# A change to a kernel

A Trainium2 kernel in raw Bass. Each change is traced through the code before it is run; then its result is given, and at the end why.

## The inputs

From the reference program:

~~~python
kernel_name = 'mk_early_fusion_embed_d1_tok_img768_r4_afc35c'
~~~

The reference program's inputs, by name, type and shape:

~~~text
x: float32 [64, 3, 224, 224]
x_txt: int32 [64, 32]
mask_BS_i1_0: int32 [64, 32]
_lenS: int32 [64]
L0_tok_W: float32 [768, 192]
L0_tok_b: float32 [192]
L0_tok_pos_table: float32 [197, 192]
L0_tok_class_token: float32 [1, 1, 192]
L0_txt_word_emb: float32 [30522, 192]
L0_txt_pos_emb: float32 [128, 192]
L0_txt_type_emb: float32 [2, 192]
L0_txt_ln_gamma: float32 [192]
L0_txt_ln_beta: float32 [192]
L0_attn_w1: float32 [16, 3]
L0_attn_b1: float32 [16]
L0_attn_w2: float32 [16, 16]
L0_attn_b2: float32 [16]
L0_attn_w3: float32 [192, 16]
L0_attn_b3: float32 [192]
L0_attn_freq: float32 [16]
L0_attn_deltas_abs: float32 [192]
L0_attn_bias: float32 [192]
L0_ffn_router_w: float32 [192, 4]
L0_ffn_router_b: float32 [4]
L0_ffn_w1: float32 [4, 192, 192]
L0_ffn_b1: float32 [4, 192]
L0_ffn_w2: float32 [4, 192, 192]
L0_ffn_b2: float32 [4, 192]
~~~

## The kernel

This version passes the check below. Parts that the changes do not touch are left out, as marked.

~~~python
import concourse.bass as bass
from concourse import mybir
F32 = mybir.dt.float32
F16 = mybir.dt.float16
I32 = mybir.dt.int32
U32 = mybir.dt.uint32
ALU = mybir.AluOpType
ACT = mybir.ActivationFunctionType
AX = mybir.AxisListType.X
B = 64
D = 192
NPATCH = 196
KC = 6
TXT = 32
L = 1 + NPATCH + TXT
NQ = 2 * B
CLS = L - 1 - 128
RW = D + 4
MEAN, RSTD, ROWID, NMR = D, D + 1, D + 2, D + 3
PAIRS = B // 2
# ... lines 21 to 29 left out
RT = 32
RG = NQ // RT
XS, WS = 16.0, 256.0
US, GS = 1024.0, 512.0
KS = 1.0 / 16
CONV_OUT = 1.0 / (KS * US * 2 * L)
CONV_BIAS = KS * 2 * L
# ... lines 37 to 43 left out
LN_EPS, TXT_EPS = 1e-5, 1e-12
# ... lines 45 to 48 left out
def build(nc, a):
    import contextlib
    ctx = contextlib.ExitStack()
    with ctx:
        def sb(name, shape, dt):
            return ctx.enter_context(nc.sbuf_tensor(name, shape, dt))
        def sem(name):
            return ctx.enter_context(nc.semaphore(name))
# ... lines 57 to 60 left out
        h = sb("h", [128, NQ, RW], F32)
        ARENA = 104576
        arena = sb("arena", [128, ARENA // 4], F32)
        top = [0]
        def carve(shape, dt):
            n = 1
            for s in shape:
                n *= s
            size = (n * (2 if dt == F16 else 4) + 31) // 32 * 8
            v = arena[:, top[0]:top[0] + size]
            top[0] += size
            assert top[0] * 4 <= ARENA, (top[0] * 4, shape)
            if dt != F32:
                v = v.bitcast(dt)
            v = v[:, 0:n]
            if len(shape) == 2:
                v = v.rearrange("p (a b) -> p a b", b=shape[1])
            elif len(shape) == 3:
                v = v.rearrange("p (a b c) -> p a b c", b=shape[1], c=shape[2])
            elif len(shape) == 4:
                v = v.rearrange("p (a b c d) -> p a b c d", b=shape[1], c=shape[2], d=shape[3])
            return v
        xin = carve([4, KC, 384], F32)
# ... lines 84 to 87 left out
        posb = carve([6, D], F32)
        lout = carve([2, D], F32)
        tokb = lout[:, 0, :]
        uclh = carve([2, D], F16)
        idsp = carve([16], I32)
        lenp = carve([16], I32)
        tmask = carve([3, 16], F32)
# ... lines 95 to 105 stand in the diff
        fused = [0]
        def slot(width):
            fused[0] += width
            assert fused[0] <= 28 * RW
            return filter_mem[:, fused[0] - width:fused[0]]
        zt, tgrid, ang, red, sin1, sin2 = (slot(L) for _ in range(6))
        cdec = slot(2 * L)
        tap = slot(2 * L).rearrange("p (a b) -> p a b", b=L)
        taphl = slot(2 * KP).bitcast(F16).rearrange("p (a b c) -> p a b c", a=2, b=2)
        fw1, fw2, fw3, fb = slot(16), slot(16), slot(D), slot(4)
        cb = slot(6).rearrange("p (a b) -> p a b", b=3)
        top[0] = 0
# ... lines 118 to 124 stand in the diff
        zthi = carve([4, 2, 2, 128], F16)
        ztlo = carve([4, 2, 2, 128], F16)
        rwraw = carve([2, E4], F32)
        rwhi = carve([2, E4], F16)
        rwlo = carve([2, E4], F16)
        logit = carve([RT, E4], F32)
        prob = carve([RT, E4], F32)
        pick = carve([RT, E4], F32)
        onehot = carve([RT, E4], F16)
        rank = carve([RT, E4], F32)
        rmax = carve([RT], F32)
        rsum = carve([RT], F32)
        run = carve([2, E4], F32)
        destf = carve([RT], F32)
        tabf = carve([4, SLOTS], F32)
        table = carve([2, SLOTS], I32)
        rstats = carve([RT, 6], F32)
        rnmr = carve([RT], F32)
# ... lines 143 to 159 left out
        mean = sb("mean", [128, NQ], F32)
        rstd = sb("rstd", [128, NQ], F32)
        s1 = sb("s1", [128, NQ], F32)
        s2 = sb("s2", [128, NQ], F32)
        dest = sb("dest", [128, NQ], I32)
        rowid = sb("rowid", [128, NQ], I32)
# ... lines 166 to 173 left out
        psum = [ctx.enter_context(nc.psum_tensor(f"bank{i}", [128, 512], F32)) for i in range(8)]
        s32, s32v, tgt, spart = small[:, 0:32], small[:, 32:64], small[:, 64:66], small[:, 66:67]
        vmask, rbias, pickw, regbase, piota = small[:, 67:68], small[:, 68:72], small[:, 72:76], small[:, 76:80], small[:, 80:81]
# ... lines 177 to 182 stand in the diff
        act_chain = sem("act_chain")
        ask = sem("ask")
        pe_filter = sem("pe_filter")
        dve_filter = sem("dve_filter")
        v = sem("vector_chain")
# ... lines 188 to 192 left out
        text_mat, text_mm, text_norm, text_affine, gb_in = (sem("text_mat"), sem("text_mm"), sem("text_norm"),
                                                            sem("text_affine"), sem("gb_in"))
# ... lines 195 to 197 left out
        h_in = sem("h_in")
        cls_split, urow_in = sem("cls_split"), sem("urow_in")
        zeroed = sem("zeroed")
        stat2 = sem("stat2")
        a_done = sem("a_done")
        u_centre, u_norm, u_norm_act, u_hi, u_lo = sem("u_centre"), sem("u_norm"), sem("u_norm_act"), sem("u_hi"), sem("u_lo")
# ... lines 204 to 219 left out
                                                         sem("fin_done"))
        t1_done, l1_done, t2_done, l2_done = sem("t1_done"), sem("l1_done"), sem("t2_done"), sem("l2_done")
        hi1_done, act_done, hi2_done = sem("hi1_done"), sem("act_done"), sem("hi2_done")
# ... lines 223 to 228 stand in the diff
        def bank3(i, n, m):
            return psum[i][:, 0:n * m].rearrange("p (a b) -> p a b", b=m)
        @block.sync
        def _(sp):
# ... lines 233 to 247 stand in the diff
            sp.dma_start(trow[0:E4, :], a["trows"]).then_inc(text_in, 16)
            def refill(lo, hi):
                with sp.Fori(lo, hi) as i:
                    for k in range(4):
                        sp.wait_ge(x_hi, 4 * i + k + 1)
                        sp.wait_ge(x_lo, 4 * i + k + 1)
                        sp.dma_start(xin[:, k, :, :], a["xt"][ds(4 * i + k + 3, 1)].rearrange("a p k t -> (a p) k t")).then_inc(x_in[k], 16)
            refill(0, 3)
            sp.wait_ge(dve_filter, 2)
            for half in range(2):
# ... lines 258 to 262 left out
                sp.dma_start(tap0_dram[half * 96:half * 96 + 96].unsqueeze(1), tap[0:96, half, 0:1]).then_inc(taps_out, 16)
            sp.wait_ge(taps_out, 16 * 8)
            sp.dma_start(ucls[0:1, 2, :], tap0_dram.unsqueeze(0)).then_inc(tap0_in, 16)
            sp.wait_ge(cls_sum, 1)
            sp.wait_ge(rows_clear, 1)
            sp.dma_start(h[CLS:CLS + 1, B:NQ, 0:D], ucls[0:1, 0:1, :].to_broadcast([1, B, D])).then_inc(h_in, 16)
            sp.wait_ge(proj_out, 1)
            for n in range(4):
                sp.dma_start(h[64 + n:65 + n, B:NQ, 0:D],
                             lout[64 * (n % 2):64 * (n % 2) + 64, n // 2, :]).then_inc(h_in, 16)
            refill(3, 5)
            sp.wait_ge(text_mm, 16)
            sp.dma_start(amat[:, 0:2 * D], a["gb"]).then_inc(gb_in, 16)
# ... lines 276 to 278 left out
            sp.dma_start(urow[0:1, :], uclh[0:1, 0, :]).then_inc(urow_in, 16)
            sp.dma_start(urow[1:2, :], uclh[0:1, 0, :]).then_inc(urow_in, 16)
            sp.dma_start(urow[2:3, :], uclh[0:1, 1, :]).then_inc(urow_in, 16)
            refill(6, 7)
            sp.wait_ge(x_hi, 29)
            sp.wait_ge(x_lo, 29)
            sp.dma_start(xin[:, 0, :, :], a["xt"][31]).then_inc(x_in[0], 16)
            sp.wait_ge(text_affine, 1)
# ... lines 287 to 293 stand in the diff
                if g >= 4:
                    sp.wait_ge(conv, g - 3)
                src = bass.AP(taps_dram.tensor, g * CG * 2 * KP + 128, [[COPY - 64, 2], [-1, 64], [1, RUN]])
# ... lines 297 to 303 left out
            sp.dma_start(h[CLS:CLS + 1, B:NQ, 0:D], ucls[0:1, 3:4, :].to_broadcast([1, B, D])).then_inc(cls_in, 16)
# ... lines 305 to 310 left out
            sp.wait_ge(scattered, 16 * (NQ + E4))
            sp.wait_ge(table_out, 1)
            def load_rows(s, k):
                for t in range(2):
                    start = sp.value_load(table[0:1, 0, ds(2 * s + t, 1)], min_val=0, max_val=DUMMY)
                    sp.dma_start(row[:, k, t, 0:RW], sorted_dram[ds(start, 128), :]).then_inc(row_in[k], 16)
            for s in range(RING):
                load_rows(s, s)
            with sp.Fori(0, STEPS // RING - 1) as i:
# ... lines 320 to 322 left out
        @block.gpsimd
        def _(pool):
            pool.memset(h[96:128, B:NQ, 0:D], 0.0).then_inc(rows_clear, 1)
# ... lines 326 to 332 stand in the diff
                    ap=idsp[:, k:k + 1].bitcast(U32), axis=0)).then_inc(gathered, 16)
            links = [0]
            def link(ins):
                links[0] += 1
                ins.then_inc(pchain, 1)
                pool.wait_ge(pchain, links[0])
# ... lines 339 to 344 left out
            link(pool.tensor_copy(amat, lenrep))
            link(pool.tensor_copy(coef[0:4], coefi[0:4]))
            link(pool.tensor_tensor(amat.rearrange("p (a b) -> p a b", b=32), amat.rearrange("p (a b) -> p a b", b=32),
                                    s32.unsqueeze(1).to_broadcast([128, 64, 32]), ALU.subtract))
            link(pool.tensor_scalar(amat, amat, 6.0, 0.2, ALU.is_equal, ALU.mult))
            link(pool.tensor_tensor(coef[0:4].rearrange("p (a b) -> p a b", b=32), coef[0:4].rearrange("p (a b) -> p a b", b=32),
                                    s32v[0:4].unsqueeze(1).to_broadcast([4, 64, 32]), ALU.subtract))
            link(pool.tensor_scalar(coef[0:4], coef[0:4], tgt[0:4, 0:1], tgt[0:4, 1:2], ALU.max, ALU.is_equal))
            a3 = amat.rearrange("p (a b) -> p a b", b=128)
            link(pool.tensor_tensor(a3, a3, tmask[:, 2, :].unsqueeze(2).to_broadcast([128, 16, 128]), ALU.mult))
            link(pool.tensor_tensor(a3, a3, blk.unsqueeze(1).to_broadcast([128, 16, 128]), ALU.mult))
            for k in range(16):
                link(pool.tensor_scalar(diag, ident[:, :], tmask[:, 1, k:k + 1], None, ALU.mult))
                link(pool.tensor_tensor(a3[:, k, :], a3[:, k, :], diag, ALU.add))
            pool.sem_inc(text_mat, 1)
            pool.wait_ge(text_norm, 1)
            pool.wait_ge(gb_in, 16)
            gam = amat[:, 0:D].unsqueeze(1).to_broadcast([128, 16, D])
# ... lines 363 to 369 stand in the diff
            for g in range(RG):
                pool.wait_ge(routed, g + 1)
                for q in range(RT * g, RT * g + RT):
# ... lines 373 to 387 left out
            with pool.Fori(0, STEPS // RING) as i:
                for k in range(RING):
                    store_rows(RING * i + k, k)
            for k in range(RING):
# ... lines 392 to 398 stand in the diff
            def pixels(n, k, turn):
                act.wait_ge(x_in[k], 16 * turn)
                act.activation(xhi[:, k % 2], xin[:, k], ACT.Copy, scale=XS).then_inc(x_hi, 1)
                act.wait_ge(proj, n)
            def steps(lo, hi):
                with act.Fori(lo, hi) as i:
# ... lines 405 to 408 left out
            act.wait_ge(ask, 1)
            act.activation(sin1[0:16], red[0:16], ACT.Sin).then_inc(act_chain, 1)
            steps(1, 2)
            act.wait_ge(ask, 3)
            act.activation(sin2[0:16], red[0:16], ACT.Sin).then_inc(act_chain, 1)
            act.activation(cdec[0:96, 0:L], tgrid[0:96], ACT.Exp, scale=cb[0:96, 0, 1:2]).then_inc(act_chain, 1)
            act.activation(cdec[0:96, L:2 * L], tgrid[0:96], ACT.Exp, scale=cb[0:96, 1, 1:2]).then_inc(act_chain, 1)
            steps(2, 3)
            act.wait_ge(ask, 4)
            act.activation(clsm[0:1, 2:3], clsm[0:1, 1:2], ACT.Sqrt).then_inc(act_chain, 1)
            steps(3, 5)
            act.wait_ge(ask, 5)
# ... lines 421 to 459 stand in the diff
                        act.wait_ge(z_t, g * (RT // 2) + t - 3)
                    act.activation(ztok[:, t % 4, 0, :], h[:, ds(RT * g + 2 * t, 1), 0:D].rearrange("p a c -> p (a c)"),
                                   ACT.Identity, scale=rstd[:, 2 * t:2 * t + 1], bias=rnmr[:, 2 * t:2 * t + 1]).then_inc(zn_act, 1)
# ... lines 463 to 465 left out
                for t in range(RT // 2):
                    if t + 2 < RT // 2:
                        znorm(t + 2)
                    act.wait_ge(z_t, g * (RT // 2) + t + 1)
                    if t >= 4:
# ... lines 471 to 477 stand in the diff
                act.activation(xthi[0:HC, k % 2], psum[k % 2][0:HC, :].rearrange("p (a b c) -> p a b c", a=2, b=2),
                               ACT.Copy, scale=US).then_inc(hi1_done, 1)
            def gelu(n, k):
                act.wait_ge(l1_done, n + 1)
                act.activation(act1[:, k % 2], bank3(2 + k % 2, 2, D), ACT.Gelu, scale=1 / (US * WS)).then_inc(act_done, 1)
            def hi2(n, k):
                act.wait_ge(t2_done, n + 1)
                act.activation(gthi[0:HC, k % 2], psum[4 + k % 2][0:HC, :].rearrange("p (a b c) -> p a b c", a=2, b=2),
                               ACT.Copy, scale=GS).then_inc(hi2_done, 1)
            def norm(n, k, use):
# ... lines 488 to 491 left out
                act.activation(x2[:, k % 4, 0, :], row[:, k, 0, 0:D], ACT.Identity, scale=row[:, k, 0, RSTD:RSTD + 1],
                               bias=row[:, k, 0, NMR:NMR + 1]).then_inc(x2_act, 1)
            def step(n, k, it):
                inside = it is not None
# ... lines 496 to 513 left out
            with act.Fori(0, STEPS // RING - 2) as i:
                for k in range(RING):
                    step(RING * i + k + RING, k, i)
            for n in range(STEPS - RING, STEPS + 2):
# ... lines 518 to 525 stand in the diff
                    o = psum[4 + k // 2][:, (k % 2) * D:(k % 2) * D + D]
                    pe.matmul(o, amat[:, kk * 128:kk * 128 + 128], we[:, kk, :], start=True, stop=False)
                    pe.matmul(o, coef[0:E4, kk * 128:kk * 128 + 128], trow[0:E4, :], start=False, stop=True).then_inc(text_mm, 1)
            pe.wait_ge(w_split, 1)
            def project(k, o, t):
                xh, xl = xhi[:, k % 2, :, t * 128:t * 128 + 128], xlo[:, k % 2, :, t * 128:t * 128 + 128]
                for c in range(KC):
                    pe.matmul(o, xh[:, c, :], whi[:, c, :], start=(c == 0), stop=False)
                    pe.matmul(o, xh[:, c, :], wlo[:, c, :], start=False, stop=False)
                    mm = pe.matmul(o, xl[:, c, :], whi[:, c, :], start=False, stop=(c == KC - 1))
                return mm
            pe.wait_ge(x_hi, 1)
            pe.wait_ge(x_lo, 1)
# ... lines 539 to 544 stand in the diff
                        n = 4 * i + k + 1
                        pe.wait_ge(x_hi, n + 1)
                        pe.wait_ge(x_lo, n + 1)
                        bank = 2 * ((k + 1) % 2)
                        project(k + 1, psum[bank][:, 0:D], 0)
                        project(k + 1, psum[bank][:, D:2 * D], 1)
                        project(k + 1, psum[bank + 1][:, 0:D], 2).then_inc(proj, 1)
                        pe.wait_ge(proj_out, n)
            steps(0, 1)
            pe.wait_ge(act_chain, 2)
            pe.matmul(psum[4][0:16, 0:L], fw2[0:16, :], sin1[0:16, :], start=True, stop=True).then_inc(pe_filter, 1)
            steps(1, 2)
            pe.wait_ge(act_chain, 3)
            for half in range(2):
                pe.matmul(psum[5 + half][0:96, 0:L], fw3[0:16, half * 96:half * 96 + 96], sin2[0:16, :],
                          start=True, stop=True).then_inc(pe_filter, 1)
# ... lines 561 to 569 left out
            pe.wait_ge(urow_in, 48)
            pe.wait_ge(proj_out, 33)
            for third in range(3):
                pe.wait_ge(u_lo, 16 * (third + 1))
                with pe.Fori(0, 4) as i:
                    for e in range(4):
                        pe.wait_ge(toep_in[e], 48 * (i + 4 * third + 1))
                        pe.wait_ge(conv_free, 4 * i + 16 * third + e + 1)
                        for c in range(CG):
# ... lines 579 to 581 left out
                            uh = uhi[:, third % 2, ds(ch, 1), :].rearrange("p a q -> p (a q)")
                            ul = ulo[:, third % 2, ds(ch, 1), :].rearrange("p a q -> p (a q)")
                            uh0 = uhi[:, third % 2, ds(ch, 1), 0:B].rearrange("p a q -> p (a q)")
                            ul0 = ulo[:, third % 2, ds(ch, 1), 0:B].rearrange("p a q -> p (a q)")
                            uc = urow[:, ds(64 * third + ch, 1)].to_broadcast([128, B])
                            o = psum[e][:, c * 128:c * 128 + 128]
                            o0, o1 = psum[e][:, c * 128:c * 128 + B], psum[e][:, c * 128 + B:c * 128 + 128]
# ... lines 589 to 601 left out
            PT = RT // 2
            with pe.Fori(0, RG) as g:
                for t in range(PT + 2):
                    if t < PT:
# ... lines 606 to 610 left out
                        for tile in range(2):
                            for c in range(2):
                                mm = pe.transpose(psum[ZB[t % 4]][0:HC, (2 * tile + c) * 128:(2 * tile + c) * 128 + 128],
# ... lines 614 to 631 left out
                pe.matmul(psum[3][:, E4 * RT:2 * E4 * RT], onesm, picks, start=True, stop=True).then_inc(z_rank, 1)
# ... lines 633 to 646 left out
            def layer(es, hi, lo, wh, wl, bank, s_done):
                for tile, e2 in enumerate(es):
                    o = psum[bank][:, tile * D:tile * D + D]
                    for c in range(2):
# ... lines 651 to 655 left out
                        mm = pe.matmul(o, lo[0:K, tile, c], w_h, start=False, stop=(c == 1))
                mm.then_inc(s_done, 1)
            def step(n, k, it, es, n1, n2):
                inside = it is not None
# ... lines 660 to 693 left out
            with pe.Fori(0, STEPS // RING - 2) as i:
# ... lines 695 to 702 left out
        def _(dve):
            count = [0]
            def link(ins):
                count[0] += 1
                ins.then_inc(v, 1)
                dve.wait_ge(v, count[0])
            def variance(chain, st, var, mu, tmp, eps):
                st2 = [st[:, :, i] for i in range(6)]
                chain(dve.tensor_tensor(mu, st2[1], st2[4], ALU.add))
                chain(dve.tensor_scalar(mu, mu, 0.5, None, ALU.mult))
                chain(dve.tensor_tensor(var, st2[1], st2[4], ALU.subtract))
                chain(dve.scalar_tensor_tensor(out=var, in0=var, scalar=0.25, in1=var, op0=ALU.mult, op1=ALU.mult))
                chain(dve.tensor_tensor(tmp, st2[2], st2[5], ALU.add))
                chain(dve.scalar_tensor_tensor(out=var, in0=tmp, scalar=1.0 / D, in1=var, op0=ALU.mult, op1=ALU.add))
                dve.tensor_scalar(var, var, eps, None, ALU.add).then_inc(ask, 1)
            def invert(chain, var, tmp, inv, answered):
                dve.wait_ge(act_chain, answered)
                chain(dve.reciprocal(inv, tmp))
                for _ in range(2):
                    chain(dve.tensor_tensor(tmp, inv, inv, ALU.mult))
                    chain(dve.tensor_tensor(tmp, tmp, var, ALU.mult))
                    chain(dve.tensor_scalar(tmp, tmp, -0.5, 1.5, ALU.mult, ALU.add))
                    chain(dve.tensor_tensor(inv, inv, tmp, ALU.mult))
# ... lines 726 to 735 stand in the diff
                                       ALU.add, ALU.mult))
                link(dve.tensor_scalar(red[0:16], ang[0:16], 1 / (2 * PI), MAGIC, ALU.mult, ALU.add))
                link(dve.tensor_scalar(red[0:16], red[0:16], -MAGIC, None, ALU.add))
                for part in (PI2A, PI2B, PI2C):
                    link(dve.scalar_tensor_tensor(out=ang[0:16], in0=red[0:16], scalar=-part, in1=ang[0:16],
                                                  op0=ALU.mult, op1=ALU.add))
                dve.tensor_scalar(red[0:16], ang[0:16], 3.1415925, -3.1415925, ALU.min, ALU.max).then_inc(ask, 1)
            c0, cu, ck, cp = (ucls[0:1, i, :] for i in range(4))
            def taps():
                dve.wait_ge(act_chain, 5)
                dve.wait_ge(pe_filter, 4)
                for half in range(2):
                    t = tap[0:96, half, :]
                    link(dve.scalar_tensor_tensor(out=t, in0=psum[5 + half][0:96, 0:L], scalar=cb[0:96, half, 0:1],
                                                  in1=cdec[0:96, half * L:half * L + L], op0=ALU.add, op1=ALU.mult))
                    link(dve.tensor_scalar(t, t, KS, None, ALU.mult))
                    link(dve.tensor_tensor(t[:, 0:1], t[:, 0:1], cb[0:96, half, 2:3], ALU.add))
                    link(dve.tensor_copy(taphl[0:96, half, 0, 128:128 + L], t))
                    dve.tensor_tensor(taphl[0:96, half, 1, 128:128 + L], t, taphl[0:96, half, 0, 128:128 + L],
                                      ALU.subtract).then_inc(dve_filter, 1)
                dve.wait_ge(dve_filter, 2)
                dve.tensor_tensor(c0, c0, cp, ALU.add).then_inc(cls_sum, 1)
                dve.wait_ge(cls_sum, 1)
                link(dve.bn_stats(cls6[0:1, 0:6], c0))
                variance(link, cls6[0:1, 0:6].unsqueeze(1), clsm[0:1, 1:2], clsm[0:1, 0:1], clsm[0:1, 2:3], LN_EPS)
            def class_token():
                invert(link, clsm[0:1, 1:2], clsm[0:1, 2:3], clsm[0:1, 3:4], 6)
                link(dve.tensor_scalar(cu, c0, clsm[0:1, 0:1], clsm[0:1, 3:4], ALU.subtract, ALU.mult))
                link(dve.tensor_scalar(uclh[0:1, 0, :], cu, US, None, ALU.mult))
                dve.scalar_tensor_tensor(out=uclh[0:1, 1, :], in0=cu, scalar=US, in1=uclh[0:1, 0, :], op0=ALU.mult,
# ... lines 766 to 768 left out
                dve.scalar_tensor_tensor(out=cp, in0=ck, scalar=CONV_OUT * US, in1=c0, op0=ALU.mult, op1=ALU.add).then_inc(cls_out, 1)
            def text_rows(half):
                for k in range(4):
                    dve.wait_ge(text_mm, 8 * half + 2 * k + 2)
                    dve.tensor_tensor(we[:, 8 * half + 2 * k:8 * half + 2 * k + 2, :], bank3(4 + k, 2, D),
                                      posb[:, 5:6, :].to_broadcast([128, 2, D]), ALU.add).then_inc(text_out, 1)
            def text_variance():
                dve.wait_ge(text_out, 8)
                for k in range(16):
                    ins = dve.bn_stats(tstats[:, k, :], we[:, k, :])
                link(ins)
                variance(link, tstats, s1[:, 0:16], mean[:, 0:16], s2[:, 0:16], TXT_EPS)
            def text_normalise():
                invert(link, s1[:, 0:16], s2[:, 0:16], rstd[:, 0:16], 7)
# ... lines 783 to 789 stand in the diff
                dve.wait_ge(x_hi, n + 1)
                dve.scalar_tensor_tensor(out=xlo[:, slot % 2, :, 0:width], in0=xin[:, slot, :, 0:width], scalar=XS,
                                         in1=xhi[:, slot % 2, :, 0:width], op0=ALU.mult, op1=ALU.subtract).then_inc(x_lo, 1)
            def tokens(n, k):
                dve.wait_ge(proj, n + 1)
                b = 2 * (n - 1)
                o0, o1 = bank3(2 * (k % 2), 2, D), psum[2 * (k % 2) + 1][:, 0:D]
                dve.scalar_tensor_tensor(out=h[:, ds(b, 2), 0:D], in0=o0, scalar=SC, in1=posb[:, 0:2, :],
                                         op0=ALU.mult, op1=ALU.add)
                dve.scalar_tensor_tensor(out=h[0:64, ds(b + B, 1), 0:D].rearrange("p a c -> p (a c)"), in0=o1[0:64],
                                         scalar=SC, in1=posb[0:64, 2, :], op0=ALU.mult, op1=ALU.add)
                dve.scalar_tensor_tensor(out=h[0:64, ds(b + B + 1, 1), 0:D].rearrange("p a c -> p (a c)"), in0=o1[64:128],
                                         scalar=SC, in1=posb[64:128, 2, :], op0=ALU.mult, op1=ALU.add).then_inc(proj_out, 1)
                dve.wait_ge(proj_out, n + 1)
                for t in range(2):
                    ins = dve.bn_stats(stats[:, ds(b + t, 1), :].rearrange("p a c -> p (a c)"),
                                       h[:, ds(b + t, 1), 0:D].rearrange("p a c -> p (a c)"))
# ... lines 807 to 815 stand in the diff
                        n = 4 * i + k + 1
                        dve.wait_ge(proj, n)
                        second(n + 1, (k + 2) % 4, i + (2 if k >= 2 else 1), 384)
                        tokens(n, k + 1)
            steps(0, 1)
            sine_argument(1)
            link(dve.memset(taphl[0:96].rearrange("p a b c -> p (a b c)").bitcast(F32), 0.0))
            link(dve.tensor_scalar(cb[0:96, :, 1], cb[0:96, :, 1], -1.0, None, ALU.mult))
            dve.tensor_scalar(cb[0:96, :, 2], cb[0:96, :, 2], CONV_BIAS, None, ALU.mult).then_inc(ask, 1)
            dve.wait_ge(ask, 3)
# ... lines 826 to 836 left out
            text_normalise()
            steps(6, 7)
            for n in range(29, 33):
# ... lines 840 to 860 stand in the diff
                dve.tensor_tensor(utmp[:, k], h[:, q, 64 * third:64 * third + 64], mean[:, q].unsqueeze(2).to_broadcast(w),
                                  ALU.subtract).then_inc(u_centre, 1)
# ... lines 863 to 869 stand in the diff
                lo = ulo[:, third % 2, :, q].rearrange("p c q -> p q c")
                dve.tensor_tensor(lo, utmp[:, k], hi, ALU.subtract).then_inc(u_lo, 1)
            def add_channels(third, i, j):
                dve.wait_ge(conv, 16 * third + 4 * i + j + 1)
                hc = h[:, :, ds(64 * third + 16 * i + 4 * j, 4)].rearrange("p q c -> p c q")
# ... lines 875 to 895 stand in the diff
                    add_channels(2, i, j)
            dve.wait_ge(conv_free, 4 + CONV_STEPS)
            dve.wait_ge(conv, CONV_STEPS)
# ... lines 899 to 908 left out
            link(dve.tensor_copy(hrow, rowid[:, :].unsqueeze(2)))
            PER, PT = 40, RT // 2
            with dve.Fori(0, RG) as g:
                n1 = [0]
                def chain(ins):
                    n1[0] += 1
                    ins.then_inc(v1, 1)
                    dve.wait_ge(v1, g * PER + n1[0])
                q0 = RT * g
                for t in range(RT):
# ... lines 919 to 925 stand in the diff
                dve.tensor_copy(h[:, ds(q0, RT), NMR:NMR + 1], rnmr.unsqueeze(2)).then_inc(z_stat, 1)
                def znorm(t):
                    if t >= 4:
                        dve.wait_ge(z_t, g * PT + t - 3)
                    dve.tensor_scalar(ztok[:, t % 4, 1, :], h[:, ds(q0 + 2 * t + 1, 1), 0:D].rearrange("p a c -> p (a c)"),
                                      mean[:, 2 * t + 1:2 * t + 2], rstd[:, 2 * t + 1:2 * t + 2], ALU.subtract,
# ... lines 932 to 934 left out
                for t in range(PT):
# ... lines 936 to 940 left out
                    dve.scalar_tensor_tensor(out=flat(ztlo[0:HC, t % 4]), in0=psum[ZB[t % 4]][0:HC, :],
                                             scalar=US, in1=flat(zthi[0:HC, t % 4]), op0=ALU.mult, op1=ALU.subtract).then_inc(z_lo, 1)
                dve.wait_ge(z_log, g * PT + PT)
                w = [128, RT, E4]
                chain(dve.scalar_tensor_tensor(out=logit, in0=bank3(2, RT, E4), scalar=1 / (US * WS),
                                               in1=rbias.unsqueeze(1).to_broadcast(w), op0=ALU.mult, op1=ALU.add))
                chain(dve.tensor_reduce(rmax, logit, AX, ALU.max))
                dve.tensor_tensor(logit, logit, rmax.unsqueeze(2).to_broadcast(w), ALU.subtract).then_inc(ask, 1)
                dve.wait_ge(z_exp, g + 1)
                chain(dve.tensor_reduce(rsum, prob, AX, ALU.add))
                chain(dve.reciprocal(rsum, rsum))
                chain(dve.tensor_tensor(prob, prob, rsum.unsqueeze(2).to_broadcast(w), ALU.mult))
                chain(dve.tensor_reduce(rmax, prob, AX, ALU.max))
                chain(dve.tensor_tensor(pick, prob, rmax.unsqueeze(2).to_broadcast(w), ALU.is_equal))
                chain(dve.tensor_tensor(pick, pick, pickw.unsqueeze(1).to_broadcast(w), ALU.mult))
                chain(dve.tensor_reduce(rmax, pick, AX, ALU.max))
                chain(dve.tensor_tensor(pick, pick, rmax.unsqueeze(2).to_broadcast(w), ALU.is_equal))
                chain(dve.tensor_scalar(rmax, piota.to_broadcast([128, RT]), CLS + 0.5, None, ALU.is_gt))
                chain(dve.tensor_scalar(rmax, rmax, tilej[:, ds(g, 1)], None, ALU.mult))
                chain(dve.tensor_scalar(rsum, rmax, -1.0, 1.0, ALU.mult, ALU.add))
                chain(dve.tensor_tensor(pick, pick, rsum.unsqueeze(2).to_broadcast(w), ALU.mult))
                dve.tensor_copy(onehot, pick).then_inc(z_pick, 1)
                dve.wait_ge(z_rank, g + 1)
                total = psum[3][:, E4 * RT:2 * E4 * RT].rearrange("p (a b) -> p a b", b=E4)
                chain(dve.tensor_copy(prob, total))
                chain(dve.memset(logit, 1.0))
                for e in range(E4):
                    ins = dve.tensor_tensor_scan(rank[:, :, e], logit[:, :, e], prob[:, :, e], run[:, 0, e:e + 1],
                                                 ALU.mult, ALU.add)
                chain(ins)
                dve.tensor_copy(run[:, 1, :], rank[:, RT - 1, :])
                chain(dve.tensor_tensor(prob, rank, prob, ALU.subtract))
                chain(dve.tensor_tensor(prob, prob, bank3(3, RT, E4), ALU.add))
                chain(dve.tensor_tensor(prob, prob, pick, ALU.mult))
                chain(dve.tensor_reduce(destf, prob, AX, ALU.add))
                chain(dve.scalar_tensor_tensor(out=destf, in0=rmax, scalar=float(1 << 20), in1=destf, op0=ALU.mult, op1=ALU.add))
                chain(dve.tensor_copy(run[:, 0, :], run[:, 1, :]))
                dve.tensor_copy(dest[:, ds(q0, RT)], destf).then_inc(routed, 1)
                assert n1[0] == PER, n1[0]
            n2 = [0]
            def tlink(ins):
                n2[0] += 1
                ins.then_inc(v2, 1)
                dve.wait_ge(v2, n2[0])
            dve.wait_ge(routed, RG)
            tlink(dve.tensor_scalar(destf[:, 0:4], run[:, 0, :], piota, None, ALU.add))
# ... lines 987 to 989 left out
            tlink(dve.tensor_scalar(tn[:, 0:4], tn[:, 0:4], 127.0, None, ALU.add))
# ... lines 991 to 1013 left out
            for one, zero, val in ((xthi, xtlo, US), (gthi, gtlo, GS)):
                dve.memset(one[96:97].rearrange("p a b c d -> p (a b c d)"), val)
                ins = dve.memset(zero[96:97].rearrange("p a b c d -> p (a b c d)"), 0.0)
            ins.then_inc(table_out, 1)
# ... lines 1018 to 1023 left out
            def residual(n, k):
                dve.wait_ge(x2_act, n + 1)
                dve.wait_ge(x2_dve, n + 1)
                dve.tensor_tensor(row[:, k, :, 0:D], row[:, k, :, 0:D], x2[:, k % 4], ALU.add).then_inc(r_done, 1)
            def low(n, k, bank, hi, lo, scale, s_hi, s_lo):
                dve.wait_ge(s_hi, n + 1)
                dve.scalar_tensor_tensor(out=flat(lo[0:HC, k % 2]), in0=psum[bank + k % 2][0:HC, :], scalar=scale,
                                         in1=flat(hi[0:HC, k % 2]), op0=ALU.mult, op1=ALU.subtract).then_inc(s_lo, 1)
            def final(n, k):
                dve.wait_ge(l2_done, n + 1)
                dve.wait_ge(r_done, n + 1)
                dve.scalar_tensor_tensor(out=row[:, k, :, 0:D], in0=bank3(6 + k % 2, 2, D), scalar=1 / (GS * WS),
                                         in1=row[:, k, :, 0:D], op0=ALU.mult, op1=ALU.add).then_inc(fin_done, 1)
# ... lines 1037 to 1070 left out
def _layout(i):
# ... lines 1072 to 1075 left out
    xt = np.empty((PAIRS, 128, KC, 3, 128), f)
# ... lines 1077 to 1080 left out
    xl = x[:, :, :, 192:196].transpose(1, 0, 3, 2).reshape(128, KC, 256)
# ... lines 1082 to 1109 left out
    zt = np.stack([t, np.cos(f(1e-4) * w), -np.sin(f(1e-4) * w)]).astype(f)
# ... lines 1111 to 1122 left out
    return {
        "xt": xt.reshape(PAIRS, 128, KC, 384), "xl": xl, "wp": g("L0_tok_W").reshape(KC, 128, D).transpose(1, 0, 2),
        "tokb": np.tile(g("L0_tok_b"), (128, 1)), "pos": pos.reshape(128, 6 * D), "cls": g("L0_tok_class_token").reshape(1, D),
# ... lines 1126 to 1129 left out
        "zt": zt, "tgrid": np.tile(t, (96, 1)), "fw1": g("L0_attn_w1").T, "fw2": g("L0_attn_w2").T, "fw3": g("L0_attn_w3").T,
# ... lines 1131 to 1150 left out
~~~

## The check

Each version is built for the chip and then run in the instruction-level simulator with its race detector on. The run must end, and the outputs must be finite and agree with the reference within bounds. A version can fail by a data race, a semaphore race, a deadlock, NaN or inf, wrong values, a read of memory that it has not written, or a refusal by the build. The simulator fills memory that was never written with NaN and refuses most reads of bytes that still belong to an earlier tile.

## Change 1, to the kernel above

~~~diff
--- before.py
+++ after.py
@@ -95,11 +95,12 @@
         blk = carve([128], F32)
         trow = carve([D], F32)
         we = carve([16, D], F32)
-        amat = carve([2048], F32)
-        coef = carve([2048], F32)
         tstats = carve([16, 6], F32)
         diag = carve([128], F32)
+        coef = carve([2048], F32)
+        stats_at = top[0]
         stats = carve([NQ, 6], F32)
+        amat = carve([2048], F32)
         lenrep, coefi = amat.bitcast(I32), coef.bitcast(I32)
         wraw = we.rearrange("p a b -> p (a b)")[:, 0:KC * D].rearrange("p (a b) -> p a b", b=D)
         filter_mem = h[0:96, NQ - 28:NQ, :].rearrange("p a b -> p (a b)")
@@ -118,7 +119,9 @@
         uhi = carve([2, TC, NQ], F16)
         ulo = carve([2, TC, NQ], F16)
         toep = carve([4, RUN], F16)
+        assert top[0] <= stats_at
         ctap = carve([4, CG, TAPW], F16)
+        assert stats_at + NQ * 6 <= top[0]
         utmp = carve([4, 8, TC], F32)
         top[0] = 0
         ztok = carve([4, 2, D], F32)
@@ -177,6 +180,7 @@
         tilej = small[:, 81:81 + RG]
         const_in = sem("const_in")
         x_in = [sem(f"x_in{i}") for i in range(4)]
+        w_in = sem("w_in")
         w_split = sem("w_split")
         x_hi, x_lo = sem("x_hi"), sem("x_lo")
         proj, proj_out = sem("proj"), sem("proj_out")
@@ -223,6 +227,7 @@
         block = ctx.enter_context(nc.Block())
         ds = bass.ds
         CONV_STEPS = D // 4
+        CONSTS = 17
         ZB = (0, 1, 4, 5)
         def flat(t):
             return t.rearrange("p a b c -> p (a b c)")
@@ -233,15 +238,16 @@
             wiring = [(ident[:, :], a["ident"]), (blk, a["blk"]), (small[:, :], a["small"]),
                       (idsp, a["idsp"]), (lenp, a["lenp"]), (rowid[:, :], a["rowid"]),
                       (posb.rearrange("p a b -> p (a b)"), a["pos"]), (tokb, a["tokb"]),
-                      (wraw, a["wp"]),
                       (zt[0:3, :], a["zt"]), (tgrid[0:96, :], a["tgrid"]),
                       (fw1[0:3, :], a["fw1"]), (fw2[0:16, :], a["fw2"]), (fw3[0:16, :], a["fw3"]),
                       (fb[0:16, :], a["fb"]), (cb[0:96, :, :], a["cb"]),
                       (ucls[0:1, 0, :], a["cls"]), (ucls[0:1, 3, :], a["pos0"])]
+            sp.dma_start(wraw, a["wp"]).then_inc(w_in, 16)
+            sp.dma_start(xin[:, 0, :, 0:256], a["xl"]).then_inc(x_in[0], 16)
+            sp.dma_start(xin[:, 1, :, :], a["xt"][0]).then_inc(x_in[1], 16)
             for dst, src in wiring:
                 sp.dma_start(dst, src).then_inc(const_in, 16)
-            sp.dma_start(xin[:, 0, :, 0:256], a["xl"]).then_inc(x_in[0], 16)
-            for n in range(1, 4):
+            for n in range(2, 4):
                 sp.dma_start(xin[:, n, :, :], a["xt"][n - 1]).then_inc(x_in[n], 16)
             sp.dma_start(lenrep, a["lenv"][0:1, :].to_broadcast([128, 2048])).then_inc(text_in, 16)
             sp.dma_start(coefi[0:E4, :], a["lenv"]).then_inc(text_in, 16)
@@ -287,7 +293,9 @@
             hj = h[:, B:NQ, :].rearrange("p (k b) c -> p k b c", b=4)
             for b4 in range(4):
                 sp.dma_start(hj[68:100, :, b4, 0:D], we[32 * b4:32 * b4 + 32, :, :]).then_inc(h_in, 16)
-            sp.wait_ge(a_done, 1)
+            sp.wait_ge(h_in, 16 * 9)
+            sp.wait_ge(urow_in, 48)
+            sp.wait_ge(a_done, 2)
             sp.wait_ge(zeroed, 2)
             sp.wait_ge(proj, 33)
             for g in range(NG):
@@ -326,7 +334,7 @@
             pool.wait_ge(rows_clear, 1)
             pool.memset(urow[:, :].bitcast(F32), 0.0).then_inc(zeroed, 1)
             pool.wait_ge(zeroed, 1)
-            pool.wait_ge(const_in, 16 * 18)
+            pool.wait_ge(const_in, 16 * CONSTS)
             pool.wait_ge(w_split, 1)
             for k in range(16):
                 pool.indirect_dma_start(we[:, k, :], None, a["word"], bass.IndirectOffsetOnAxis(
@@ -363,7 +371,7 @@
             bet = amat[:, D:2 * D].unsqueeze(1).to_broadcast([128, 16, D])
             link(pool.tensor_tensor(we, we, gam, ALU.mult))
             pool.tensor_tensor(we, we, bet, ALU.add).then_inc(text_affine, 1)
-            pool.wait_ge(a_done, 1)
+            pool.wait_ge(a_done, 2)
             pool.wait_ge(h_in, 16 * 9)
             pool.wait_ge(proj, 33)
             pool.memset(ctap.rearrange("p a c t -> p (a c t)").bitcast(F32), 0.0).then_inc(zeroed, 1)
@@ -392,7 +400,7 @@
                 pool.wait_ge(row_out[k], 32 * STEPS // RING)
         @block.scalar
         def _(act):
-            act.wait_ge(const_in, 16 * 18)
+            act.wait_ge(w_in, 16)
             act.activation(whi, wraw, ACT.Copy, scale=WS).then_inc(act_chain, 1)
             act.wait_ge(x_in[0], 16)
             act.activation(xhi[:, 0, :, 0:256], xin[:, 0, :, 0:256], ACT.Copy, scale=XS).then_inc(x_hi, 1)
@@ -421,39 +429,51 @@
             act.activation(s2[:, 0:16], s1[:, 0:16], ACT.Sqrt).then_inc(act_chain, 1)
             steps(5, 8)
             act.wait_ge(ask, 6)
-            act.activation(s2[:, :], s1[:, :], ACT.Sqrt).then_inc(act_chain, 1)
+            act.activation(s2[:, 0:B], s1[:, 0:B], ACT.Sqrt).then_inc(act_chain, 1)
             def first_part(third, i, k):
                 dst = uhi[:, third % 2, :, ds(32 * i + 8 * k, 8)].rearrange("p c q -> p q c")
                 act.activation(dst, utmp[:, k], ACT.Copy).then_inc(u_hi, 1)
+            def normalised(third, i, k):
+                for t in range(8):
+                    q = 32 * i + 8 * k + t
+                    ins = act.activation(utmp[:, k, t, :],
+                                         h[:, ds(q, 1), 64 * third:64 * third + 64].rearrange("p a c -> p (a c)"),
+                                         ACT.Identity, scale=s2[:, ds(q, 1)], bias=s1[:, ds(q, 1)])
+                ins.then_inc(u_norm_act, 1)
             act.wait_ge(a_done, 1)
+            act.wait_ge(text_affine, 1)
+            with act.Fori(0, 2) as i:
+                for k in range(4):
+                    normalised(0, i, k)
+                    act.wait_ge(u_norm_act, 4 * i + k + 1)
+                    first_part(0, i, k)
+                act.wait_ge(u_lo, 4 * i + 4)
+            act.wait_ge(ask, 7)
+            act.activation(s2[:, B:NQ], s1[:, B:NQ], ACT.Sqrt).then_inc(act_chain, 1)
+            act.wait_ge(a_done, 2)
             for third in range(3):
                 if third == 2:
                     act.wait_ge(conv, CONV_STEPS // 3)
-                with act.Fori(0, 4) as i:
+                with act.Fori(0 if third else 2, 4) as i:
                     for k in range(4):
                         if third and k % 2:
                             act.wait_ge(u_lo, 16 * third + 4 * i + k - 3)
-                            for t in range(8):
-                                q = 32 * i + 8 * k + t
-                                ins = act.activation(utmp[:, k, t, :],
-                                                     h[:, ds(q, 1), 64 * third:64 * third + 64].rearrange("p a c -> p (a c)"),
-                                                     ACT.Identity, scale=s2[:, ds(q, 1)], bias=s1[:, ds(q, 1)])
-                            ins.then_inc(u_norm_act, 1)
+                            normalised(third, i, k)
                             for j in (k - 1, k):
                                 if j % 2:
-                                    act.wait_ge(u_norm_act, 8 * third + 2 * i + (k + 1) // 2 - 8)
+                                    act.wait_ge(u_norm_act, 8 * third + 2 * i + (k + 1) // 2)
                                 else:
-                                    act.wait_ge(u_norm, 8 * third + 2 * i + (k + 1) // 2 + 8)
+                                    act.wait_ge(u_norm, 8 * third + 2 * i + (k + 1) // 2)
                                 first_part(third, i, j)
                         elif third == 0:
-                            act.wait_ge(u_norm, 4 * i + k + 1)
+                            act.wait_ge(u_norm, 4 * i + k - 7)
                             first_part(third, i, k)
             act.wait_ge(d_in, 96)
             act.activation(rwhi[0:HC], rwraw[0:HC], ACT.Copy, scale=WS).then_inc(d_split, 1)
             act.activation(w1hi[0:HC + 1], w1raw[0:HC + 1], ACT.Copy, scale=WS).then_inc(d_split, 1)
             act.activation(w2hi[0:HC + 1], w2raw[0:HC + 1], ACT.Copy, scale=WS).then_inc(d_split, 1)
             with act.Fori(0, RG) as g:
-                act.wait_ge(ask, g * 2 + 7)
+                act.wait_ge(ask, g * 2 + 8)
                 act.activation(s2[:, 0:RT], s1[:, 0:RT], ACT.Sqrt).then_inc(act_chain, 1)
                 def znorm(t):
                     if t >= 4:
@@ -471,7 +491,7 @@
                         act.wait_ge(z_log, g * (RT // 2) + t - 3)
                     act.activation(zthi[0:HC, t % 4], psum[ZB[t % 4]][0:HC, :].rearrange("p (a b c) -> p a b c", a=2, b=2),
                                    ACT.Copy, scale=US).then_inc(z_hi, 1)
-                act.wait_ge(ask, g * 2 + 8)
+                act.wait_ge(ask, g * 2 + 9)
                 act.activation(prob, logit, ACT.Exp).then_inc(z_exp, 1)
             def hi1(n, k):
                 act.wait_ge(t1_done, n + 1)
@@ -518,8 +538,6 @@
                 step(n, n % RING, None)
         @block.tensor
         def _(pe):
-            pe.wait_ge(const_in, 16 * 18)
-            pe.matmul(psum[4][0:16, 0:L], fw1[0:3, :], zt[0:3, :], start=True, stop=True).then_inc(pe_filter, 1)
             def text(half):
                 for k in range(8):
                     kk = half * 8 + k
@@ -539,6 +557,8 @@
             for t in range(2):
                 mm = project(0, psum[0][:, t * D:t * D + D], t)
             mm.then_inc(proj, 1)
+            pe.wait_ge(const_in, 16 * CONSTS)
+            pe.matmul(psum[4][0:16, 0:L], fw1[0:3, :], zt[0:3, :], start=True, stop=True).then_inc(pe_filter, 1)
             def steps(lo, hi):
                 with pe.Fori(lo, hi) as i:
                     for k in range(4):
@@ -726,10 +746,8 @@
             def deviation(chain, st, var, mu, tmp, inv, eps, answered):
                 variance(chain, st, var, mu, tmp, eps)
                 invert(chain, var, tmp, inv, answered)
-            dve.wait_ge(const_in, 16 * 18)
             dve.wait_ge(act_chain, 1)
             dve.scalar_tensor_tensor(out=wlo, in0=wraw, scalar=WS, in1=whi, op0=ALU.mult, op1=ALU.subtract).then_inc(w_split, 1)
-            link(dve.tensor_tensor(posb[:, 0:5, :], posb[:, 0:5, :], tokb.unsqueeze(1).to_broadcast([128, 5, D]), ALU.add))
             def sine_argument(layer):
                 dve.wait_ge(pe_filter, layer + 1)
                 link(dve.tensor_scalar(ang[0:16], psum[4][0:16, 0:L], fb[0:16, layer:layer + 1], fb[0:16, 2:3],
@@ -783,7 +801,6 @@
                 for k in range(16):
                     ins = dve.tensor_scalar(we[:, k, :], we[:, k, :], mean[:, k:k + 1], rstd[:, k:k + 1], ALU.subtract, ALU.mult)
                 ins.then_inc(text_norm, 1)
-            sine_argument(0)
             SC = 1 / (XS * WS)
             def second(n, slot, turn, width):
                 dve.wait_ge(x_in[slot], 16 * turn)
@@ -807,9 +824,12 @@
                 return ins
             second(0, 0, 1, 256)
             second(1, 1, 1, 384)
+            dve.wait_ge(const_in, 16 * CONSTS)
+            link(dve.tensor_tensor(posb[:, 0:5, :], posb[:, 0:5, :], tokb.unsqueeze(1).to_broadcast([128, 5, D]), ALU.add))
             dve.wait_ge(proj, 1)
             dve.scalar_tensor_tensor(out=lout, in0=bank3(0, 2, D), scalar=SC, in1=posb[:, 3:5, :], op0=ALU.mult,
                                      op1=ALU.add).then_inc(proj_out, 1)
+            sine_argument(0)
             def steps(lo, hi):
                 with dve.Fori(lo, hi) as i:
                     for k in range(4):
@@ -840,21 +860,16 @@
                 if n < 32:
                     dve.wait_ge(proj, n)
                     second(n + 1, (n + 1) % 4, (n + 1) // 4 + 1, 384)
-                tokens(n, n % 4)
+                ins = tokens(n, n % 4)
+            link(ins)
+            def scales(lo, hi, answered):
+                deviation(link, stats[:, lo:hi, :], s1[:, lo:hi], mean[:, lo:hi], s2[:, lo:hi], rstd[:, lo:hi], LN_EPS, answered)
+                link(dve.tensor_scalar(s2[:, lo:hi], rstd[:, lo:hi], US, None, ALU.mult))
+                dve.scalar_tensor_tensor(out=s1[:, lo:hi], in0=mean[:, lo:hi], scalar=-1.0, in1=s2[:, lo:hi], op0=ALU.mult,
+                                         op1=ALU.mult).then_inc(a_done, 1)
             dve.wait_ge(urow_in, 48)
-            dve.wait_ge(h_in, 16 * 9)
-            with dve.Fori(0, 8) as i:
-                for k in range(8):
-                    ins = dve.bn_stats(stats[:, ds(8 * i + k + B, 1), :].rearrange("p a c -> p (a c)"),
-                                       h[:, ds(8 * i + k + B, 1), 0:D].rearrange("p a c -> p (a c)"))
-                ins.then_inc(stat2, 1)
-            dve.wait_ge(stat2, 8)
-            deviation(link, stats, s1[:, :], mean[:, :], s2[:, :], rstd[:, :], LN_EPS, 8)
-            link(dve.tensor_scalar(s2[:, :], rstd[:, :], US, None, ALU.mult))
-            dve.scalar_tensor_tensor(out=s1[:, :], in0=mean[:, :], scalar=-1.0, in1=s2[:, :], op0=ALU.mult,
-                                     op1=ALU.mult).then_inc(a_done, 1)
-            dve.wait_ge(a_done, 1)
             dve.wait_ge(proj, 33)
+            scales(0, B, 8)
             def normalise(third, i, k, nth):
                 q = ds(32 * i + 8 * k, 8)
                 w = [128, 8, TC]
@@ -863,7 +878,8 @@
                 dve.wait_ge(u_centre, nth)
                 dve.tensor_tensor(utmp[:, k], utmp[:, k], s2[:, q].unsqueeze(2).to_broadcast(w), ALU.mult).then_inc(u_norm, 1)
             def split(third, i, k, nth):
-                dve.wait_ge(u_norm, nth)
+                if nth is not None:
+                    dve.wait_ge(u_norm, nth)
                 dve.wait_ge(u_hi, 16 * third + 4 * i + k + 1)
                 q = ds(32 * i + 8 * k, 8)
                 hi = uhi[:, third % 2, :, q].rearrange("p c q -> p q c")
@@ -875,21 +891,34 @@
                 dve.scalar_tensor_tensor(out=hc, in0=bank3(j, 4, NQ), scalar=CONV_OUT, in1=hc, op0=ALU.mult,
                                          op1=ALU.add).then_inc(conv_free, 1)
             dve.sem_inc(conv_free, 4)
-            with dve.Fori(0, 4) as i:
+            dve.wait_ge(h_in, 16 * 9)
+            with dve.Fori(0, 2) as i:
                 for k in range(4):
-                    normalise(0, i, k, 4 * i + k + 1)
+                    for t in range(8):
+                        q = B + 32 * i + 8 * k + t
+                        ins = dve.bn_stats(stats[:, ds(q, 1), :].rearrange("p a c -> p (a c)"),
+                                           h[:, ds(q, 1), 0:D].rearrange("p a c -> p (a c)"))
+                    ins.then_inc(stat2, 1)
+                    split(0, i, k, None)
+            dve.wait_ge(stat2, 8)
+            scales(B, NQ, 9)
+            dve.wait_ge(a_done, 2)
+            dve.wait_ge(u_lo, 8)
+            with dve.Fori(2, 4) as i:
                 for k in range(4):
-                    split(0, i, k, 4 * i + k + 1)
+                    normalise(0, i, k, 4 * i + k - 7)
+                for k in range(4):
+                    split(0, i, k, 4 * i + k - 7)
                 dve.wait_ge(u_lo, 4 * i + 4)
             for third in range(1, 3):
                 with dve.Fori(0, 4) as i:
                     for k in (0, 2):
-                        normalise(third, i, k, 8 * third + 2 * i + k // 2 + 9)
+                        normalise(third, i, k, 8 * third + 2 * i + k // 2 + 1)
                     for k in range(4):
                         add_channels(third - 1, i, k)
                         if third == 2 and k == 0:
                             dve.wait_ge(conv, 16)
-                        split(third, i, k, 8 * third + 2 * i + k // 2 + 9)
+                        split(third, i, k, 8 * third + 2 * i + k // 2 + 1)
                     dve.wait_ge(u_lo, 16 * third + 4 * i + 3)
             with dve.Fori(0, 4) as i:
                 for j in range(4):
@@ -919,7 +948,7 @@
                     ins = dve.bn_stats(rstats[:, t, :], h[:, ds(q0 + t, 1), 0:D].rearrange("p a c -> p (a c)"))
                 chain(ins)
                 mu, inv = mean[:, 0:RT], rstd[:, 0:RT]
-                deviation(chain, rstats, s1[:, 0:RT], mu, s2[:, 0:RT], inv, LN_EPS, g + 9)
+                deviation(chain, rstats, s1[:, 0:RT], mu, s2[:, 0:RT], inv, LN_EPS, g + 10)
                 chain(dve.scalar_tensor_tensor(out=rnmr, in0=mu, scalar=-1.0, in1=inv, op0=ALU.mult, op1=ALU.mult))
                 dve.tensor_copy(h[:, ds(q0, RT), MEAN:MEAN + 1], mu.unsqueeze(2))
                 dve.tensor_copy(h[:, ds(q0, RT), RSTD:RSTD + 1], inv.unsqueeze(2))
~~~

### Trace

1. The diff, hunk by hunk.
- Arena: `amat` moves behind `stats`; `coef` and `stats` move; `stats_at` is recorded.
- Two asserts around `ctap` place `stats` inside `toep`-end..`ctap`-end.
- New semaphore `w_in`; `CONSTS = 17`.
- SP: `wp`, `xl` and `xt[0]` are issued first; `wraw` leaves `wiring`.
- SP: waits on `h_in`, `urow_in` and `a_done` 2 before the Toeplitz loads.
- Pool: `16 * CONSTS`; `a_done` 2.
- ACT: waits `w_in`; Sqrt split in halves; `normalised` for images 0..63 before text rows; `u_norm` and `u_norm_act` renumbered; `ask` +1.
- PE: the filter matmul moves behind the first projection.
- DVE: `posb` add and `sine_argument(0)` move; `scales` called twice; bn_stats of the second half interleaved with `split`.

2. Count of `wiring`: ident, blk, small, idsp, lenp, rowid, posb, tokb are 8; zt, tgrid 2; fw1, fw2, fw3 3; fb, cb 2; ucls twice 2. The total is 17, equal to `CONSTS`. All increments of `const_in` are awaited at the full 272, so no partial count is used.

3. Who needs constants before the new waits? ACT reads `wraw` after `w_in` 16, one DMA. The DVE `wlo` reads `wraw` after `act_chain` 1, which follows `w_in`. PE needs `whi` and `wlo`: `pe.wait_ge(w_split, 1)`, which follows. PE `text` is only a definition there; its calls are in omitted lines, after the const wait presumably, as the wait precedes `steps(0, 1)`. ACT's first read that depends on constants: `sin1` after `ask` 1, whose producer follows the const wait. `cdec` Exp reads `tgrid` and `cb` after `ask` 3. These close.

4. Can PE and DVE deadlock early? PE: `w_split`, `x_hi` 1, `x_lo` 1, project, `proj` 1, const, fw1 matmul, `steps`. DVE: `wlo`, `second(0)`, `second(1)`, const, `posb`, `proj` 1, `lout`, `sine_argument(0)` waiting `pe_filter` 1. ACT lines after `xhi[:,0]` are partly omitted, with `steps(0,1)` before `ask` 1. `sine_argument(0)` now precedes DVE `steps(0, 1)`; it also did before. ACT `steps(0,1)` calls pixels needing `proj` n. PE `steps(0,1)` trip 0 k=0: n=1, projects slot 1, needs `x_hi` 2; then waits `proj_out` 1. That is met by `lout`. DVE then runs tokens. No cycle.

5. `act_chain` numbering: whi 1, sin1 2, sin2 3, Exp 4 and 5, Sqrt 6, Sqrt text 7, Sqrt half 8, Sqrt half 9, router g+10. The DVE calls: `scales(0, B, 8)`, `scales(B, NQ, 9)`, router `g + 10`. They agree.

6. `ask` numbering: sine 0 gives 1, sine 1 gives 2, cb gives 3 (with `dve.wait_ge(ask, 3)`), class variance 4, text variance 5, first half 6, second half 7, then router g=0 gives 8 for variance and 9 for logit. ACT waits `g*2+8` and `g*2+9`: match.

7. PSUM bank 4 for the filter matmul: `psum[4][0:16, 0:L]`; projections use banks 0 to 3. No other use early. PE matmul reads `zt` from `filter_mem`, in `h` rows 100..127. The first tokens write `h` b = 0.. and B+b up to 64+63; the images' second rows at n write b+B=64+2(n-1). The filter memory timing is unaltered for late ones; `zt` is consumed before `steps`.

8. `DVE v` chain: `link` counts on `v`. The `posb` link moves after `second`; `link` waits `count[0]` and the order of links is the program order. The loops do not use link inside. `ins = tokens(n, n % 4)` then `link(ins)`: tokens returns `ins`, the last bn_stats (`return ins` seen in context). Does that instruction already carry an increment? The hunk at 807 begins with `return ins`, right after the printed bn_stats. The text part uses `link(ins)` on bn_stats; here a bn_stats result without then_inc appears likewise. In the old code tokens' result was discarded after n=32. Since `tokens` is called within loops, `ins` cannot have a v increment there. One completion wait on the last bn_stats covers earlier ones since the DVE queue is strict FIFO and each instruction starts after the pipe drain.

9. Does stats of images 0..63 come entirely from tokens? tokens n covers b = 2(n-1), t 0..1, for n=1..32: columns 0..63. `stats` h[:, q] for q < 64 is complete on all 128 partitions: first `out=h[:, ds(b, 2)]`. So first-half statistics need nothing from `h_in`. `h[:, 0:B]` is tokens 0..127, the second half 128.. plus cls, text. Good.

10. Now the arena. What does the stats region overlap? Old phase layout: `trow`, `we` [16,192], `tstats`, `diag`, `coef` 8192 bytes, `stats` 128*6*4=3072 bytes, `amat` 8192 bytes. Second phase: `uhi`, `ulo`, `toep`, then `ctap`, then `utmp`. The asserts place `stats` wholly within [toep end, ctap end]. `uhi` [2, 64, 128] F16 is 32768 bytes, `ulo` the same, total 65536. If the asserts fail, the build refuses; need values.

11. First-phase sum. `xin` 4*6*384*4 = 36864. Lines 84–87 left out: `xhi` and `xlo` [2, KC, 384] F16 are indexed `k % 2`, each 2*6*384*2 = 9216, and `whi`, `wlo` [KC, D] F16 each 2304: total 23040. Subtotal 59904. `posb` 4608 gives 64512; `lout` 1536 gives 66048; `uclh` 768 gives 66816; `idsp` and `lenp` 128 gives 66944; `tmask` 192 gives 67136; `blk` 512 gives 67648; `trow` 768 gives 68416; `we` 12288 gives 80704; `tstats` 384 gives 81088; `diag` 512 gives 81600; `coef` 8192 gives 89792. So `stats_at` is 89792 bytes; `stats` ends at 92864; `amat` ends at 101056, under 104576. The sum before the change has the same members.

12. Second phase: after `ulo` 65536. `toep` [4, RUN] F16 and `ctap` [4, CG, TAPW] with RUN, CG, TAPW in omitted lines. CG is 4 (`CONV_STEPS = D // 4`). `utmp` [4, 8, 64] F32 is 8192 bytes; it must end within 104576, so `ctap` ends at most 96384. `stats` end 92864 must be at most `ctap` end: a window of 3520 bytes. Both sizes depend on unseen constants. RUN: the Toeplitz copy covers CG channels of 2*KP each; KP is at least 128+L = 357; perhaps 384 or so. RUN ≈ 3*2*KP+KP+... With KP≈384, RUN = CG*2*KP − 128 = 2944, `toep` 4*2944*2 = 23552, ending 89088, below 89792. `ctap` then needs 3776 bytes or more: 4*4*TAPW*2 = 32*TAPW, TAPW ≥ 118; TAPW of 230 (L plus one) gives 7360 and an end of 96448, close to 96384. This is consistent with tight sizes, and the asserts look tuned to them; the unseen constants leave it unclosed.

13. Then which early buffers overlap `uhi`/`ulo` bytes 0..65536? `xin`, `xhi`/`xlo`, weights, `posb` up to byte 64512, and `lout` 64512..66048. The new code writes `uhi` before `a_done` 2. `uhi` 0..32768 lies in `xin`; third 0 uses half 0, 0..16384: `xin` slots 0 and 1 (9216 each). Last readers: `second` on DVE and pixels on ACT, for n = 32; finished before `proj` 33, which precedes `a_done` 1. `ulo` half 0: 32768..49152 covers `xin` tail and `xhi`/`xlo` (36864..55296). PE's reads end at `proj` 33, awaited by DVE (`dve.wait_ge(proj, 33)`) before `scales`. Good. `lout` source DMAs to `h` lie above half 0; they matter to third 1 and, past 65536, to `toep`, both after `h_in` 144.

14. `uclh` at 66048..66816 lies in `toep`: SP waits `urow_in` 48 on itself before toep loads. `we` at 68416..80704 lies in `toep` and is the source of the four `h_in` DMAs: SP now waits `h_in` 16*9. The count of `h_in`: class 1, n 4, b4 4 = 9. Good. `coef` 81600..89792 mostly in `toep`: read by PE text matmuls, finished before `text_mm` 16 and so text. `trow` likewise.

15. `ctap` at ~89088+: overlaps the `coef` tail, `stats` and the front of `amat`. Pool memsets `ctap` after `a_done` 2 and `h_in`. `stats` last read is in `scales(B, NQ)`, before `a_done` 2. Closed; Pool itself read `amat` earlier in its add, `text_affine`, whose completion SP awaits before issuing the DMAs counted in `h_in`, which the pool awaits.

16. `utmp` at ~96448..104640 or thereabouts: overlaps `amat` (92864..101056). ACT writes `utmp` in `normalised(0, ...)` after `act.wait_ge(text_affine, 1)`. Readers of `amat`: PE text matmuls and the pool's gam/bet reads, done at `text_affine`; the pool add is the last `amat` reader. Closed. Does `utmp` overlap `stats`? The assert `stats_at + NQ*6 <= top[0]` before `utmp` closes it.

17. Can ACT's wait on `text_affine` block DVE? The producer chain: text_normalise on DVE comes before steps(6,7); pool then needs `gb_in`, issued by SP after `text_mm` 16. No dependence on `a_done`. SP waits `text_affine` after `refill(6,7)`. Good.

18. s1, s2 use. `s1[:, 0:B]` by `scales(0)`: chain writes var into s1, `ask` 6, ACT Sqrt to `s2[:, 0:B]`; invert uses s2 as tmp. The final s1 write increments `a_done` 1. ACT waits `a_done` 1, reads s1/s2 in 0..63. Then `scales(B, NQ)` uses columns 64..127: disjoint. The text stage used columns 0..15 earlier on DVE, linked. `variance`'s first `var` step depends on stats written by bn_stats: `link(ins)` closes the first half, `stat2` 8 the second.

19. Does DVE need to wait on its own last `ask` increment in `variance`? `invert` waits `act_chain`, which depends on it. Final: `dve.wait_ge(a_done, 2)` closes s1, s2 and `mean` for normalise.

20. Early loop, DVE and ACT. ACT trip i=0: k=0..3: normalised(0,0,k) writes utmp[k], `u_norm_act` 1..4, first_part, `u_hi` 1..4; then waits `u_lo` 4. DVE trip: bn_stats of 8, `stat2` +1, split(0,0,k) waits `u_hi` k+1, writes `u_lo` k+1. split reads utmp[k], written by ACT before `u_hi`: completion implied, since first_part waits on it. At i=1, `u_norm_act` 5..8, `u_hi` 5..8, `u_lo` 8. `stat2` totals 2*4 = 8: matches; columns B + 32i + 8k + t cover 64..127. DVE waits `h_in` 144 beforehand.

21. Does that `h_in` wait include everything for h's second half? Tokens' h[0:64] writes of DVE: `proj_out` waits exist inside tokens. `rows_clear`, pool memset of 96:128, precedes the SP class copy via wait; DVE's order with `rows_clear` comes through `h_in`. Fine.

22. ACT reads h[:, 0:64] after `a_done` 1, DVE-ordered. No one writes those until add_channels, later.

23. Middle: ACT Sqrt waits `ask` 7: produced by DVE after loop; ACT's last early wait `u_lo` 8 produced in DVE loop. Then `a_done` 2, third 0 i = 2, 3: waits `u_norm` 4i+k−7: i=2,k=0 is 1; i=3,k=3 is 8. DVE normalise nth: 4i+k−7, same. `u_centre` uses the same nth: `dve.wait_ge(u_centre, nth)`, fresh count 1..8. Split waits `u_hi` 4i+k+1 = 9..16; ACT's u_hi total: 8+8 = 16. `u_lo` end 4i+4 = 16.

24. Before normalise i=2, utmp[0..3] was last read by split, `u_lo` 8 is awaited. At i=3, `u_lo` 12 awaited.

25. Third 1: normalise k 0,2: nth 8*1+2*0+0+1 = 9, after 8. ACT even j wait: 8+0+(1+1)//2 = 9 for k=1, j=0; k=3, j=2: 8+2 = 10; DVE k=2: 8+1+1 = 10. Odd: `u_norm_act` 9 for k=1 at i=0: prior total 8, so 9. Match. Third 2, i=3, k=3: 16+6+2 = 24; total u_norm 8+8+8 = 24; u_norm_act 8+8+8 = 24. DVE split for odd k: nth 8*third+2i+k//2+1: k=1 gives 9, k=3 gives 10; satisfied already; ACT data via `u_hi`. Good.

26. ACT's third-1 odd write to utmp[1] waits `u_lo` 16+0+1−3 = 14 at i=0,k=1: `u_lo` 14 means split(0,3,1) done. Good.

27. Conv start: PE waits `u_lo` 16*(third+1) and `urow_in`. `toep` loads need `zeroed` 2, from the pool memset. Pool waits `a_done` 2, `h_in`, `proj` 33: no dependence on `u_lo` 16. DVE reaches `a_done` 2 after ACT's early loop: no cycle.

28. Waits removed: the DVE wait on `urow_in` remains. SP's early wait for `h_in` is on itself, with we sources ready. `x_in[0]`, `x_in[1]` have one increment each before refill, as before; the refill order is unchanged.

29. `xl` first load versus DMA order: `xin[:, 0, :, 0:256]` is a separate region of new memory; nothing wrote before.

30. Operand legality: `normalised` in new form is the moved code with [P,1] scale. `bn_stats` with q = B+32*i+... uses ds of an expression as before. The Fori bounds (0,2) and (2,4) resemble `steps`. Two SBUF inputs start at partition 0.

31. Weighing: every semaphore count agrees, and overlaps are closed by lines. The riskiest access is ACT's early `utmp` write over `amat`, closed by `act.wait_ge(text_affine, 1)`. The remaining doubt is the two arena asserts, which rest on unseen RUN and TAPW; the window is consistent with estimates. The forecast is that it passes.

Verdict before the run: it passes the check (chance of passing: 77 in 100).

### Result

The version passed the check.

## Why change 1 passed

A near version failed with a data race:

~~~text
RaceCondition: Single-core race (core 0)
READ(arena) without proper synchronization with prior op WRITE(arena) which is DVE instruction #301, but this READ is only synchronized with DVE instructions through #300.
Prior Instruction I-14030 : DVE BNStats wait:S[proj_out]>=33 out=[dt.float32@arena_set+22820:[[26144, 128], [1, 6]]] in=[dt.float32@h_set+12152:[[25088, 128], [1, 192]]] 
Current Instruction I-14034 : DVE TensorTensor wait:S[proj]>=33 out=[dt.float32@mean_set:[[128, 128], [1, 64]]] in=[dt.float32@arena_set+22449:[[26144, 128], [6, 64]], dt.float32@arena_set+22452:[[26144, 128], [6, 64]]] op=AluOpType.add  update:S[vector_chain]++1
~~~

From that version to this one:

~~~diff
--- before.py
+++ after.py
@@ -861,5 +861,6 @@
                     dve.wait_ge(proj, n)
                     second(n + 1, (n + 1) % 4, (n + 1) // 4 + 1, 384)
-                tokens(n, n % 4)
+                ins = tokens(n, n % 4)
+            link(ins)
             def scales(lo, hi, answered):
                 deviation(link, stats[:, lo:hi, :], s1[:, lo:hi], mean[:, lo:hi], s2[:, lo:hi], rstd[:, lo:hi], LN_EPS, answered)
~~~

The change computes image statistics in two halves. Before it, one `deviation` ran after `dve.wait_ge(stat2, 8)`. That was a wait on later increments of the same engine, so it also covered the first-half rows that `tokens` had written. Now `scales(0, B, 8)` reads rows 0..63 before any `stat2` increment.

The line that keeps this right is `link(ins)` after the last `tokens`. `vector_chain` is raised by the last `bn_stats`, and DVE waits for it. ScalarE and VectorE queues are strict FIFO by the skill pages, so the row before it is covered too.

The near version lacks only `ins =` and `link(ins)`. Its message names the pair. The write is a BNStats at arena offset 22820, which is 22448 + 62 * 6, so row 62, reading `h` at 62 * 196 = 12152. The read is the TensorTensor over [6, 64] from 22449, the first add of `variance`. The waits on `urow_in` and `proj` order other work, not that write.

The deciding rule is the message's: a DVE read must be synchronised with the DVE write before it. The VectorE page agrees that the DRAIN does not make a same-engine read-after-write safe.

On a chip. No chip run of this version is shown, and a pass in the simulator leaves that open.

The trace in hindsight. Step 8 decided it, with step 18's line that `link(ins)` closes the first half. Step 8's reason is partly false: "each instruction starts after the pipe drain". The skill page says an instruction that is not held starts earlier and that the DRAIN is no visibility fence; the semaphore wait is what closes it.

Step 16 is false at "~96448..104640": 104640 exceeds the `ARENA` of 104576, which the assert in `carve` forbids, so `utmp` ends no later than 104576. The figure comes from step 12, whose estimated `ctap` end of 96448 already exceeds the bound of 96384 that the same step derives, so the estimates are not "consistent" with the window as steps 12 and 31 say.

Step 11's 89792 is confirmed: 22448 * 4 = 89792. Steps 3, 12 and 13 rested on left-out lines or guesses; the pass settles step 12's two asserts. Step 31 ranked the `utmp` write riskiest, but the near version broke elsewhere.

To carry over. When a reduction over statistics is split so that its first half is read before a later semaphore wait that used to cover it, check that a completion wait or an explicit drain before the read still covers the last writer of that half, even on the same VectorE queue.
